# Completion semaphores for the stacked query and key operands: one per block and operand instead of one per block

A Trainium2 kernel in raw Bass, reviewed for correctness before it was run.

## The reference

~~~python
import numpy as np
import jax
import jax.numpy as jnp
def _softmax(x, axis=-1):
    return jax.nn.softmax(x, axis=axis)
def _gelu(x):
    return jax.nn.gelu(x, approximate=True)
def _silu(x):
    return jax.nn.silu(x)
def _sigmoid(x):
    return jax.nn.sigmoid(x)
def _layernorm(x, axis=-1, eps=1e-05):
    m = jnp.mean(x, axis=axis, keepdims=True)
    v = jnp.var(x, axis=axis, keepdims=True)
    return (x - m) / jnp.sqrt(v + eps)
def _scatter_add(tgt, idx, src, axis=0):
    return tgt.at[idx].add(src)
def _segment_sum(src, seg, n):
    return jax.ops.segment_sum(src, seg, n)
kernel_name = 'mk_adj_preln_d4_adj_r2_dd4dc1'
def setup_inputs(seed: int=0):
    np.random.seed(seed)
    _w = jnp.asarray
    def _rec_inputs():
        import jax
        import jax.numpy as jnp
        _gk = jax.random.key(seed)
        x = 7.22e-05 + 1 * jax.random.normal(jax.random.fold_in(_gk, 1), (16, 512, 256), jnp.float32)
        _a = jax.random.bernoulli(jax.random.fold_in(_gk, 2), 0.015625, (16, 512, 512))
        _a = jnp.logical_or(_a, jnp.swapaxes(_a, -1, -2))
        _a = jnp.logical_or(_a, jnp.eye(512, dtype=bool))
        adj = _a.astype(jnp.int32)
        return (x, adj)
    x, adj = _rec_inputs()
    def _L0_gnn_setup():
        import jax, jax.numpy as jnp
        import numpy as np
        NEG_INF = -1000000000.0
        ALPHA = 0.1
        key = jax.random.key(seed)
        k1, k2, k3, k4, k5 = jax.random.split(key, 5)
        B, N, Din, Dout = (8, 1024, 256, 256)
        features = jax.random.normal(k1, (B, N, Din), dtype=jnp.float32)
        graph = jax.random.randint(k2, (B, N, N), 0, 2, dtype=jnp.int64)
        lim_w = 1.414 * np.sqrt(6.0 / (Din + Dout))
        w = jax.random.uniform(k3, (Din, Dout), jnp.float32, -lim_w, lim_w)
        lim_a = 1.414 * np.sqrt(6.0 / (Dout + 1))
        a1 = jax.random.uniform(k4, (Dout, 1), jnp.float32, -lim_a, lim_a)
        a2 = jax.random.uniform(k5, (Dout, 1), jnp.float32, -lim_a, lim_a)
        return {'features': features, 'graph': graph, 'w': w, 'a1': a1, 'a2': a2}
    _L0_gnn_all = _L0_gnn_setup()
    _L0_gnn_in = {k: v for k, v in _L0_gnn_all.items() if k in ('w', 'a1', 'a2')}
    del _L0_gnn_all
    def _L1_gnn_setup():
        import jax, jax.numpy as jnp
        import numpy as np
        B, N, D = (8, 512, 256)
        NH = 8
        DK = D // NH
        key = jax.random.key(seed)
        ks = jax.random.split(key, 6)
        x = jax.random.normal(ks[0], (B, N, D), dtype=jnp.float32)
        adj = jax.random.randint(ks[1], (B, N, N), 0, 2, dtype=jnp.int32)
        adj = jnp.maximum(adj, jnp.eye(N, dtype=jnp.int32)[None])
        s = 1.0 / np.sqrt(D)
        Wq = jax.random.normal(ks[2], (D, D), dtype=jnp.float32) * s
        Wk = jax.random.normal(ks[3], (D, D), dtype=jnp.float32) * s
        Wv = jax.random.normal(ks[4], (D, D), dtype=jnp.float32) * s
        Wo = jax.random.normal(ks[5], (D, D), dtype=jnp.float32) * s
        return {'x': x, 'adj': adj, 'Wq': Wq, 'Wk': Wk, 'Wv': Wv, 'Wo': Wo}
    _L1_gnn_all = _L1_gnn_setup()
    _L1_gnn_in = {k: v for k, v in _L1_gnn_all.items() if k in ('Wq', 'Wk', 'Wv', 'Wo')}
    del _L1_gnn_all
    def _L2_gnn_setup():
        import jax, jax.numpy as jnp
        import numpy as np
        B, N, IN_DIM, OUT_DIM, H = (512, 128, 256, 256, 8)
        D = OUT_DIM // H
        key = jax.random.key(seed)
        k1, k2, k3, k4 = jax.random.split(key, 4)
        x = jax.random.normal(k1, (B, N, IN_DIM), dtype=jnp.float32)
        adj = jax.random.randint(k2, (B, N, N), 0, 2, dtype=jnp.int32)
        W = jax.random.normal(k3, (IN_DIM, OUT_DIM), dtype=jnp.float32) / np.sqrt(IN_DIM).astype(np.float32)
        a = jax.random.normal(k4, (H, 2 * D), dtype=jnp.float32) * 0.1
        return {'x': x, 'adj': adj, 'W': W, 'a': a}
    _L2_gnn_all = _L2_gnn_setup()
    _L2_gnn_in = {k: v for k, v in _L2_gnn_all.items() if k in ('W', 'a')}
    del _L2_gnn_all
    def _L3_gnn_setup():
        import jax, jax.numpy as jnp
        import numpy as np
        B, N, H, NH = (8, 512, 256, 8)
        DK = H // NH
        key = jax.random.key(seed)
        ks = jax.random.split(key, 6)
        x = jax.random.normal(ks[0], (B, N, H), dtype=jnp.float32)
        adj = jax.random.randint(ks[1], (B, N, N), 0, 2, dtype=jnp.int32)
        adj = jnp.maximum(adj, jnp.eye(N, dtype=jnp.int32)[None])
        s = 1.0 / np.sqrt(H)
        Wq = jax.random.normal(ks[2], (H, H), dtype=jnp.float32) * s
        Wk = jax.random.normal(ks[3], (H, H), dtype=jnp.float32) * s
        Wv = jax.random.normal(ks[4], (H, H), dtype=jnp.float32) * s
        Wg = jax.random.normal(ks[5], (H, 2 * H), dtype=jnp.float32) * (1.0 / np.sqrt(2 * H))
        bg = jnp.zeros((H,), dtype=jnp.float32)
        return {'x': x, 'adj': adj, 'Wq': Wq, 'Wk': Wk, 'Wv': Wv, 'Wg': Wg, 'bg': bg}
    _L3_gnn_all = _L3_gnn_setup()
    _L3_gnn_in = {k: v for k, v in _L3_gnn_all.items() if k in ('Wq', 'Wk', 'Wv', 'Wg', 'bg')}
    del _L3_gnn_all
    return {'x': x, 'adj': adj, 'L0_gnn_w': _L0_gnn_in['w'], 'L0_gnn_a1': _L0_gnn_in['a1'], 'L0_gnn_a2': _L0_gnn_in['a2'], 'L1_gnn_Wq': _L1_gnn_in['Wq'], 'L1_gnn_Wk': _L1_gnn_in['Wk'], 'L1_gnn_Wv': _L1_gnn_in['Wv'], 'L1_gnn_Wo': _L1_gnn_in['Wo'], 'L2_gnn_W': _L2_gnn_in['W'], 'L2_gnn_a': _L2_gnn_in['a'], 'L3_gnn_Wq': _L3_gnn_in['Wq'], 'L3_gnn_Wk': _L3_gnn_in['Wk'], 'L3_gnn_Wv': _L3_gnn_in['Wv'], 'L3_gnn_Wg': _L3_gnn_in['Wg'], 'L3_gnn_bg': _L3_gnn_in['bg']}
def reference(x, adj, L0_gnn_w, L0_gnn_a1, L0_gnn_a2, L1_gnn_Wq, L1_gnn_Wk, L1_gnn_Wv, L1_gnn_Wo, L2_gnn_W, L2_gnn_a, L3_gnn_Wq, L3_gnn_Wk, L3_gnn_Wv, L3_gnn_Wg, L3_gnn_bg):
    import jax
    import jax.numpy as jnp
    def _L0_gnn_ref(features, graph, w, a1, a2):
        import jax, jax.numpy as jnp
        import numpy as np
        NEG_INF = -1000000000.0
        ALPHA = 0.1
        hidden = jnp.einsum('bni,io->bno', features, w)
        s1 = hidden @ a1
        s2 = hidden @ a2
        e = jax.nn.leaky_relu(s1 + jnp.swapaxes(s2, 1, 2), negative_slope=ALPHA)
        e = jnp.where(graph == 0, NEG_INF, e)
        attn = jax.nn.softmax(e, axis=-1)
        h_prime = jnp.einsum('bij,bjo->bio', attn, hidden)
        return jax.nn.elu(h_prime)
    def _L1_gnn_ref(x, adj, Wq, Wk, Wv, Wo):
        import jax, jax.numpy as jnp
        import numpy as np
        B, N, D = (8, 512, 256)
        NH = 8
        DK = D // NH
        b, n, d = x.shape
        sqrt_dk = jnp.asarray(np.sqrt(DK), dtype=x.dtype)
        def heads(t):
            return t.reshape(b, n, NH, DK).transpose(0, 2, 1, 3)
        q = heads(x @ Wq)
        k = heads(x @ Wk)
        v = heads(x @ Wv)
        scores = jnp.einsum('bhnd,bhmd->bhnm', q, k) / sqrt_dk
        mask = adj.astype(bool)[:, None]
        scores = jnp.where(mask, scores, -jnp.inf)
        attn = jax.nn.softmax(scores, axis=-1)
        out = jnp.einsum('bhnm,bhmd->bhnd', attn, v)
        out = out.transpose(0, 2, 1, 3).reshape(b, n, d)
        return jax.nn.relu(out) @ Wo
    def _L2_gnn_ref(x, adj, W, a):
        import jax, jax.numpy as jnp
        import numpy as np
        B, N, IN_DIM, OUT_DIM, H = (512, 128, 256, 256, 8)
        D = OUT_DIM // H
        b, n, _ = x.shape
        h = (x @ W).reshape(b, n, H, D)
        a1, a2 = (a[:, :D], a[:, D:])
        s_i = jnp.einsum('bnhd,hd->bnh', h, a1)
        s_j = jnp.einsum('bnhd,hd->bnh', h, a2)
        e = s_i[:, :, None, :] + s_j[:, None, :, :]
        e = jax.nn.leaky_relu(e, negative_slope=0.2)
        mask = (adj != 0)[..., None]
        e = jnp.where(mask, e, -jnp.inf)
        alpha = jax.nn.softmax(e, axis=2)
        alpha = jnp.nan_to_num(alpha, nan=0.0)
        out = jnp.einsum('bijh,bjhd->bihd', alpha, h).reshape(b, n, OUT_DIM)
        return jax.nn.elu(out)
    def _L3_gnn_ref(x, adj, Wq, Wk, Wv, Wg, bg):
        import jax, jax.numpy as jnp
        import numpy as np
        B, N, H, NH = (8, 512, 256, 8)
        DK = H // NH
        b, n, h = x.shape
        q = (x @ Wq.T).reshape(b, n, NH, DK)
        k = (x @ Wk.T).reshape(b, n, NH, DK)
        v = (x @ Wv.T).reshape(b, n, NH, DK)
        scores = jnp.einsum('bqhd,bkhd->bhqk', q, k) / jnp.sqrt(jnp.float32(DK))
        mask = (adj != 0)[:, None, :, :]
        scores = jnp.where(mask, scores, -jnp.inf)
        attn = jax.nn.softmax(scores, axis=-1)
        c = jnp.einsum('bhqk,bkhd->bqhd', attn, v).reshape(b, n, h)
        gate = jax.nn.sigmoid(jnp.concatenate([c, x], axis=2) @ Wg.T + bg)
        return gate * x + (1.0 - gate) * c
    h = jnp.maximum(_layernorm(x, axis=-1), 0.0)
    x = x + _L0_gnn_ref(h, adj, L0_gnn_w, L0_gnn_a1, L0_gnn_a2)
    h = jnp.maximum(_layernorm(x, axis=-1), 0.0)
    x = x + _L1_gnn_ref(h, adj, L1_gnn_Wq, L1_gnn_Wk, L1_gnn_Wv, L1_gnn_Wo)
    h = jnp.maximum(_layernorm(x, axis=-1), 0.0)
    x = x + _L2_gnn_ref(h, adj, L2_gnn_W, L2_gnn_a)
    h = jnp.maximum(_layernorm(x, axis=-1), 0.0)
    x = x + _L3_gnn_ref(h, adj, L3_gnn_Wq, L3_gnn_Wk, L3_gnn_Wv, L3_gnn_Wg, L3_gnn_bg)
    return x
_drawn_inputs = setup_inputs
def setup_inputs(seed=0):
    import zlib
    import numpy as np
    out = dict(_drawn_inputs(seed))
    spreads = {'L3_gnn_bg': (0.0, 0.611)}
    factors = {'L2_gnn_a': 2.71, 'L3_gnn_Wq': 3.8, 'L3_gnn_Wk': 3.584}
    for name, (base, spread) in spreads.items():
        noise = np.random.default_rng([zlib.crc32(name.encode()), seed]).standard_normal(out[name].shape)
        drawn = base * np.exp(spread * noise) if base else spread * noise
        out[name] = jnp.asarray(drawn.astype(out[name].dtype))
    for name, factor in factors.items():
        out[name] = (out[name] * factor).astype(out[name].dtype)
    return out
~~~

## The kernel before

This version passed the check below.

Parts that the change does not touch are left out, as marked.

~~~python
from contextlib import ExitStack
import concourse.bass as bass
from concourse import mybir
F32 = mybir.dt.float32
F32R = mybir.dt.float32r
BF16 = mybir.dt.bfloat16
I32 = mybir.dt.int32
ALU = mybir.AluOpType
ACT = mybir.ActivationFunctionType
AX_X = mybir.AxisListType.X
P = 128
B, N, D = 16, 512, 256
H, DK = 8, 32
NT = N // P
DC = D // P
PAIRS = B // 2
EPS = 1e-5
MASKED = -1e30
BIG = 3.0e38
SCALE = float(DK) ** -0.5
SLOPE0, SLOPE2 = 0.1, 0.2
XW = DK + 1
VISITS = 8
LAG = 2
# ... lines 25 to 28 left out
def prepare(v):
# ... lines 30 to 33 left out
    if layer(v) == 2:
        return norm + [("rows", v), ("cols", v), ("vp", v, 0), ("vp", v, 1)]
    return norm + [("vp", v, 0), ("vp", v, 1), ("qk", v, 0, 0), ("qk", v, 0, 1)] \
        + ([("maskt", v, 0), ("maskt", v, 1)] if layer(v) == 1 else [])
def attend(v):
# ... lines 39 to 72 left out
def merge(main, side, start, end):
    out, done = [], 0
    for n, step in enumerate(main):
        while done < len(side) and n >= start + (end - start) * done / len(side):
            out.append(side[done])
            done += 1
        out.append(step)
    return out + side[done:]
def turn():
    out = []
    for v in range(VISITS):
# ... lines 84 to 86 left out
        if layer(v) in (1, 3):
            half = next(i for i, s in enumerate(main) if s == ("sc", v, 16))
            late = [("qk", v, 1, 0), ("qk", v, 1, 1)]
            first, second = main[:half], main[half:]
            k = next((i for i, s in enumerate(ahead) if s[0] in ("vp", "s2", "rows")), 0)
            out += merge(first, late + before + ahead[:k], 1, len(first))
            out += merge(second, ahead[k:], 3, len(second) - 1)
        else:
            out += merge(main, before + ahead, 1, len(main))
    return out + finish(VISITS - 1)
PROLOGUE = prepare(0)
TURN = turn()
TIMELINE = PROLOGUE + TURN
EVENTS = {
# ... lines 101 to 103 left out
    "s2": ["s2_made", "s2_ready"], "v0": ["v_made", "v_ready"], "vp": ["v_made", "v_ready"],
    "qk": ["qk_made", "hi_ready", "lo_ready"],
    "rows": ["rows_made", "rows_ready"], "cols": ["cols_made", "cols_ready"],
    "vx": ["vx_ready"], "mc": ["mc_ready"], "ms": ["ms_made", "ms_ready"],
# ... lines 108 to 124 left out
AT, PER, AHEAD = {}, {}, {}
# ... lines 126 to 133 left out
CREDIT = dict(PER)
MISC = ("ht", "s2", "v0", "vp", "qk", "rows", "cols", "maskt", "ms", "rb", "y", "cn", "gate")
MISC_LAST = {"ht": "ht_ready", "s2": "s2_ready", "v0": "v_ready", "vp": "v_ready", "qk": "lo_ready",
# ... lines 137 to 139 left out
misc_pro = [s for s in PROLOGUE if s[0] in MISC]
assert len(misc_turn) % 2 == 0
def build(nc, x_in, adj_in, w0, w0t, a12_in, wq1, wk1, wv1, wo1, w2, w2t, a_gat, wq3, wk3, wv3, wg3, bg, out):
    with ExitStack() as ctx:
        def sb(name, shape, dt=F32):
            return ctx.enter_context(nc.sbuf_tensor(name, shape, dt))
        def ps(name, shape, dt=F32):
            return ctx.enter_context(nc.psum_tensor(name, shape, dt))
        def sem(name):
            return ctx.enter_context(nc.semaphore(name))
# ... lines 150 to 161 left out
        nsj = [sb(f"nsj{g}", [P, NT, H]) for g in range(2)]
        adj = [sb(f"adj{i}", [P, N], I32) for i in range(2)]
        bn = sb("bn", [P, NT, 6])
        mv = sb("mv", [P, NT, 2])
        rstd = sb("rstd", [P, NT])
        vare = sb("vare", [P, NT])
        power = sb("power", [P, NT])
        hi = [sb(f"hi{i}", [P, N], F32R) for i in range(2)]
        lo = [sb(f"lo{i}", [P, N], F32R) for i in range(2)]
        stack = [[sb(f"stack_{'qk'[w]}{b}", [96, 4, N], F32R) for w in range(2)] for b in range(2)]
        moved = [sb(f"moved{i}", [P, N]) for i in range(4)]
        probs = [sb(f"probs{i}", [P, N]) for i in range(4)]
        shift = sb("shift", [P, 4 * H])
        sums = [sb(f"sums{i}", [P, 2, 4, 4]) for i in range(2)]
        rinv = sb("rinv", [P, 4, 4])
        probs_t = [sb(f"probs_t{i}", [P, 4, NT, 2 * P]) for i in range(2)]
        edges = [probs_t[0][:, 2 * i:2 * i + 2, :, :].rearrange("p a b c -> p (a b c)")
                 .rearrange("p (t n) -> p t n", t=NT) for i in range(2)]
        rb = sb("rb", [P, N])
        ot = sb("ot", [P, DC, N])
        vx = sb("vx", [P, NT, H, 2 * XW])
        msum = sb("msum", [P, NT, H, XW])
        part = [sb(f"part{i}", [P, NT, 2 * XW]) for i in range(2)]
        diff = sb("diff", [P, NT, XW])
        numer = sb("numer", [P, NT, H, XW])
        z = sb("z", [P, NT, D])
        ez = sb("ez", [P, NT, D])
        tanh = ez[:, 0:2, :]
        small = sb("small", [P, 4 * NT])
        w_s = {n: sb("w_" + n, [P, DC, D]) for n in ("q1", "k1", "v1", "o1", "2", "q3", "k3", "v3")}
        w0_s = sb("w0_s", [P, DC, D + 1])
        w0_2 = sb("w0_2", [P, DC, P])
        wg_s = sb("wg_s", [P, 4, D])
        wt_s = ez
        a12 = sb("a12", [P, DC, 2])
        adiag = sb("adiag", [P, DC, 40])
        wa = sb("wa", [P, DC, 40])
        bg_s = sb("bg_s", [1, D])
        ident = sb("ident", [P, P])
        ident_b = sb("ident_b", [P, P], BF16)
        ones = sb("ones", [1, P])
        pscore = [ps(f"pscore{i}", [P, N]) for i in range(2)]
        ptrans = [ps(f"ptrans{i}", [P, N]) for i in range(2)]
        pout = [ps(f"pout{i}", [P, N]) for i in range(2)]
        pmisc = [ps(f"pmisc{i}", [P, N]) for i in range(2)]
        pmisc_b = [p[:, :].bitcast(BF16) for p in pmisc]
        S = {e: sem("s_" + e) for e in sorted({e for s in TIMELINE for e in events_of(s)})}
        x_loaded = [sem(f"x_loaded{g}") for g in range(2)]
        adj_loaded = [sem(f"adj_loaded{i}") for i in range(2)]
        out_stored = [sem(f"out_stored{g}") for g in range(2)]
        stacked = [sem(f"stacked{b}") for b in range(2)]
        w_loaded = sem("w_loaded")
        credits = sem("credits")
        carried = sem("carried")
        setup_pool = sem("setup_pool")
        setup_pe = sem("setup_pe")
        setup_dve = sem("setup_dve")
        link_dve = sem("link_dve")
        link_act = sem("link_act")
        link_pool = sem("link_pool")
        class Walk:
            def __init__(self, eng, link=None):
                self.eng, self.link, self.linked, self.i, self.base = eng, link, 0, None, 0
            def at(self, event, step):
                here = TIMELINE_AT[self.place]
                n = AT[event, step] + 1
                if self.i is None:
                    return CREDIT[event] + n - PER[event] + AHEAD[event]
                if TURN_AT[step] > self.place - len(PROLOGUE):
                    n -= PER[event]
                return self.i * PER[event] + CREDIT[event] + AHEAD.get(event, 0) + n
            def wait(self, event, step, apart=False):
                value = self.at(event, step)
                (self.wait_apart if apart and self.i is not None else self.eng.wait_ge)(S[event], value)
            def wait_apart(self, semaphore, value):
                self.eng.wait_ge(semaphore, value)
                self.eng.sem_inc(carried, 1)
            def chain(self, instruction, apart=False):
                self.linked += 1
                instruction.then_inc(self.link, 1)
                turns = 0 if self.i is None else self.i * self.per
                (self.wait_apart if apart and self.i is not None else self.eng.wait_ge)(
                    self.link, turns + self.base + self.linked)
            def run(self, eng_loop, do, per=0):
                self.per = per
                for self.place, step in enumerate(PROLOGUE):
                    do(step)
                self.base, self.linked = self.linked, 0
                with eng_loop(0, PAIRS) as i:
                    self.i = i
                    for n, step in enumerate(TURN):
                        self.place = len(PROLOGUE) + n
                        do(step)
                assert self.linked == per, self.linked
        TURN_AT = {s: n for n, s in enumerate(TURN)}
        TIMELINE_AT = TIMELINE
        def misc_bank(w, step):
            seq = misc_pro if w.i is None else misc_turn
            n = seq.index(step)
            return n, n % 2
        def misc_free(w, step):
            n, bank = misc_bank(w, step)
            if w.i is None:
                if n >= 2:
                    w.wait(MISC_LAST[misc_pro[n - 2][0]], misc_pro[n - 2])
            else:
                last = misc_turn[n - 2]
                w.wait(MISC_LAST[last[0]], last)
                if n < 2:
                    w.wait(MISC_LAST[misc_pro[-1][0]], misc_pro[-1])
            return bank
        trs = [s for s in TURN if s[0] == "tr"]
        tr_at = {s: n for n, s in enumerate(trs)}
        scs = [s for s in TURN if s[0] in ("sc", "e")]
        sc_at = {s: n for n, s in enumerate(scs)}
        assert len(trs) % 4 == 0 and len(scs) % 4 == 0 and [s[1:] for s in trs] == [s[1:] for s in scs]
        moves = {s: "probst_by_" + mover(s) for s in trs}
        score_of = {s: ("sc" if layer(s[1]) in (1, 3) else "e",) + s[1:] for s in trs}
        def unpack(n):
            return n // 16, (n // 4) % 4, n % 4
        qks = [s for s in TURN if s[0] == "qk"]
        assert len(qks) % 2 == 0
        def adj_count(w, v, t):
            if w.i is None:
                return CREDIT_ADJ + t + 1
            return w.i * 2 * NT + CREDIT_ADJ + NT + (0 if graph(v) == 1 else NT) + t + 1
        CREDIT_ADJ = 2 * NT
        def last_scores(w, step):
            _, v, b, _ = step
            here = TURN_AT[step]
            mine = [s for s in scs if s[0] == "sc" and unpack(s[2])[0] == b]
            before = [s for s in mine if TURN_AT[s] < here]
            return before[-1] if before else mine[-1]
        def last_of(w, kind, step):
            mine = [s for s in TURN if s[0] == kind]
            before = [s for s in mine if TURN_AT[s] < TURN_AT[step]]
            return before[-1] if before else mine[-1]
        def stage_free(w, eng, step):
            n = qks.index(step)
            last = qks[n - 2]
            b = last[2]
            done = [s for s in qks if s[2] == b]
            count = 16 * 12 * (done.index(last) + 1)
            if w.i is None:
                return
            turns = w.i * (16 * 12 * len(done)) + 16
            if n - 2 < 0:
                return eng.wait_ge(stacked[b], turns)
            eng.wait_ge(stacked[b], turns + count)
        def move_probs_t(w, step, copy):
            _, v, n = step
            bank = tr_at[step] % 2
            w.wait("probst_made", step)
            if layer(v) == 0:
                if v == 0 and n < 2:
                    w.wait("out_made", ("pv", 7, 3))
                elif n >= 2:
                    w.wait("out_made", ("pv0", v, n - 2))
                else:
                    w.wait("out_made", ("pv0", 0, n + 2))
                dst = probs_t[1][:, n % 2, :, 0:P]
                src = ptrans[bank][:, :].rearrange("p (c q) -> p c q", c=NT)
                return copy(dst, src)
            b, t, head = unpack(n)
            buf = (n // 8) % 2
            if n % 8 < 2:
                if n // 8 >= 2:
                    w.wait("out_made", ("pv", v, n // 8 - 2))
                elif v % 2 == 1:
                    w.wait("out_made", ("pv", v - 1, n // 8 + 2))
                elif v == 2:
                    w.wait("out_made", ("pv0", 1, 3))
                else:
                    w.wait("pc_made", ("pc", v - 1, H - 1))
                    w.wait("out_made", ("pv", 3, 3))
            dst = probs_t[buf][:, head, :, (t % 2) * P:(t % 2 + 1) * P]
            return copy(dst, ptrans[bank][:, :].rearrange("p (c q) -> p c q", c=NT))
        block = ctx.enter_context(nc.Block())
        @block.sync
        def _(sp):
            for name, src in (("q1", wq1), ("k1", wk1), ("v1", wv1), ("o1", wo1), ("2", w2),
                              ("q3", wq3), ("k3", wk3), ("v3", wv3)):
                sp.dma_start(w_s[name][:, :, :], src.rearrange("(c p) n -> p c n", p=P)).then_inc(w_loaded, 16)
            sp.dma_start(w0_s[:, :, 0:D], w0.rearrange("(c p) n -> p c n", p=P)).then_inc(w_loaded, 16)
            sp.dma_start(wg_s[:, :, :], wg3.rearrange("(c p) n -> p c n", p=P)).then_inc(w_loaded, 16)
            sp.dma_start(wt_s[:, 0:2, :], w0t.rearrange("(c p) n -> p c n", p=P)).then_inc(w_loaded, 16)
            sp.dma_start(wt_s[:, 2:4, :], w2t.rearrange("(c p) n -> p c n", p=P)).then_inc(w_loaded, 16)
            sp.dma_start(a12[:, :, :], a12_in.rearrange("(c p) o -> p c o", p=P)).then_inc(w_loaded, 16)
            sp.dma_start(bg_s[:, :], bg.rearrange("(a n) -> a n", a=1)).then_inc(w_loaded, 16)
            sp.wait_ge(setup_pool, 1)
            for h in range(H):
                rows_h = slice(32 * (h % 4), 32 * (h % 4) + 32)
                sp.dma_start(adiag[rows_h, h // 4, h:h + 1],
                             a_gat[h, DK:2 * DK].rearrange("(p o) -> p o", o=1)).then_inc(w_loaded, 16)
                sp.dma_start(adiag[rows_h, h // 4, 32 + h:33 + h],
                             a_gat[h, 0:DK].rearrange("(p o) -> p o", o=1)).then_inc(w_loaded, 16)
            def load_x(index, g):
                sp.dma_start(x[g][:, :, :], x_in[index, :, :].rearrange("(t p) d -> p t d", p=P))\
                    .then_inc(x_loaded[g], 16)
            def do(step):
                kind, v = step[0], step[1]
                g = graph(v)
                if kind == "mask":
                    first = w.i is None
                    index = 0 if first else ((2 * w.i + 2) % B if g == 0 else 2 * w.i + 1)
                    for t in range(NT):
                        sp.wait_ge(S["adj_used"], adj_count(w, v, t - 2))
                        sp.dma_start(adj[t % 2][:, :], adj_in[index, t * P:(t + 1) * P, :])\
                            .then_inc(adj_loaded[t % 2], 16)
                if kind == "qk":
                    _, _, b, which = step
                    w.wait("hi_ready", step, apart=True)
                    w.wait("lo_ready", step, apart=True)
                    if not (w.i is None):
                        w.wait("scores_made", last_scores(w, step))
                    n = qks.index(step) % 2
                    parts = (hi, hi, lo) if which == 0 else (hi, lo, hi)
                    for r, src in enumerate(parts):
                        for head in range(4):
                            sp.dma_start(stack[b][which][32 * r:32 * r + 32, head, :].bitcast(F32),
                                         src[n][32 * head:32 * head + 32, :].bitcast(F32)).then_inc(stacked[b], 16)
                if kind == "gate" and step[2] == 1:
                    w.wait("y_ready", step)
                    where = 2 * w.i + g
                    sp.dma_start(out[where, :, :].rearrange("(t p) d -> p t d", p=P), hn[g][:, :, :])\
                        .then_inc(out_stored[g], 16)
                    load_x((2 * w.i + 2 + g) % B, g)
            load_x(0, 0)
            load_x(1, 1)
            sp.wait_ge(credits, 1)
            w = Walk(sp)
            w.run(sp.Fori, do)
            for g in range(2):
                sp.wait_ge(out_stored[g], 16 * (PAIRS + 1))
                sp.wait_ge(x_loaded[g], 16 * (PAIRS + 1))
        @block.gpsimd
        def _(pool):
            gp = nc.gpsimd
            for e in S:
                start = CREDIT_ADJ if e == "adj_used" else CREDIT[e]
                pool.sem_inc(S[e], start)
            for s in stacked + out_stored:
                pool.sem_inc(s, 16)
            pool.sem_inc(credits, 1)
            gp.memset(adiag[:, :, :], 0.0).then_inc(setup_pool, 1)
            gp.memset(ident[:, :], 0.0)
            gp.memset(ident_b[:, :], 0.0)
            gp.memset(power[:, :], -0.5)
            gp.memset(ones[:, :], 1.0).then_inc(setup_pool, 1)
            pool.wait_ge(setup_pool, 2)
            gp.affine_select(out=ident[:, :], in_=ident[:, :], compare_op=ALU.not_equal, fill=1.0,
                             base=0, pattern=[[-1, P]], channel_multiplier=1).then_inc(setup_pool, 1)
            gp.affine_select(out=ident_b[:, :], in_=ident_b[:, :], compare_op=ALU.not_equal, fill=1.0,
                             base=0, pattern=[[-1, P]], channel_multiplier=1).then_inc(setup_pool, 1)
            w = Walk(pool, link_pool)
            def do(step):
                kind, v = step[0], step[1]
                g = graph(v)
                if kind == "stats":
                    w.wait("stats_ready", step, apart=True)
                    w.chain(gp.tensor_scalar(vare[:, :], mv[:, :, 1], EPS, None, op0=ALU.add))
                    gp.tensor_tensor(rstd[:, :], vare[:, :], power[:, :], ALU.pow)\
                        .then_inc(S["rstd_ready"], 1)
                if kind == "pc":
                    h = step[2]
                    w.wait("pc_ready", step)
                    w.wait("head_ready", last_of(w, "pc", step))
                    w.wait("ms_ready", ("ms", v, NT - 1))
                    src = part[h % 2]
                    def col(t):
                        return t[g][:, :, h:h + 1].broadcast_to([P, NT, XW])
                    w.chain(gp.tensor_tensor(diff[:, :, :], msum[:, :, h, :], src[:, :, XW:2 * XW], ALU.subtract))
                    w.chain(gp.tensor_tensor(diff[:, :, :], diff[:, :, :], col(eb), ALU.mult))
                    w.chain(gp.tensor_tensor(numer[:, :, h, :], src[:, :, 0:XW], col(ea), ALU.mult))
                    gp.tensor_tensor(numer[:, :, h, :], numer[:, :, h, :], diff[:, :, :], ALU.add)\
                        .then_inc(S["head_ready"], 1)
            w.run(pool.Fori, do, per=sum({"stats": 1, "pc": 3}.get(s[0], 0) for s in TURN))
        @block.scalar
        def _(act):
            sc = nc.scalar
            w = Walk(act, link_act)
            act.wait_ge(credits, 1)
            def do(step):
                kind, v = step[0], step[1]
                g = graph(v)
                bank = misc_bank(w, step)[1] if kind in MISC else None
                if kind == "ht":
                    w.wait("ht_made", step)
                    sc.activation(ht[g][:, step[2], :], pmisc[bank][:, :], ACT.Relu).then_inc(S["ht_ready"], 1)
                if kind == "s2":
                    w.wait("s2_made", step)
                    sc.activation(s2b[g][:, :], pmisc[bank][:, :], ACT.Copy).then_inc(S["s2_ready"], 1)
# ... lines 454 to 457 left out
                if kind == "vp":
                    j = step[2]
                    w.wait("v_made", step)
                    sc.activation(val[g][:, 2 * j:2 * j + 2, 0:D],
                                  pmisc[bank][:, :].rearrange("p (t d) -> p t d", t=2), ACT.Copy)\
                        .then_inc(S["v_ready"], 1)
                if kind == "qk":
                    w.wait("qk_made", step)
                    n = qks.index(step) % 2
                    stage_free(w, act, step)
                    sc.activation(hi[n][:, :], pmisc[bank][:, :], ACT.Copy).then_inc(S["hi_ready"], 1)
# ... lines 469 to 502 left out
                if kind == "sc":
                    n = sc_at[step]
                    b, t, head = unpack(step[2])
                    w.wait("scores_moved", step)
                    probs_free(w, n)
                    sc.activation(probs[n % 4][:, :], moved[n % 4][:, :], ACT.Exp, scale=-1.0,
                                  bias=shift[:, step[2]:step[2] + 1],
                                  accum_out=sums[g][:, b, t, head:head + 1]).then_inc(S["probs_ready"], 1)
                if kind == "tr" and mover(step) == "act":
                    move_probs_t(w, step, lambda o, i: sc.activation(o, i, ACT.Copy))\
# ... lines 513 to 528 left out
        LINKS = {"stats": 1, "emax": 2, "e": 1, "rows": 2, "elu": 1, "gate": 1, "z2": 2, "pv0": 1, "rb": 1}
        @block.vector
        def _(dve):
# ... lines 532 to 542 left out
            def do(step):
                kind, v = step[0], step[1]
                g = graph(v)
                L = layer(v)
                bank = misc_bank(w, step)[1] if kind in MISC else None
                turns = 0 if w.i is None else w.i
                if kind == "mask":
                    for t in range(NT):
                        first = w.i is None
                        seen = (t // 2 + 1) if first else turns * 4 + 2 + (0 if g == 1 else 2) + t // 2 + 1
                        dve.wait_ge(adj_loaded[t % 2], 16 * seen)
                        ins = vec.tensor_scalar(mask[g][:, t, :], adj[t % 2][:, :], 0.0, MASKED,
                                                op0=ALU.is_equal, op1=ALU.mult)
                        ins.then_inc(S["adj_used"], 1)
                    w.eng.wait_ge(S["adj_used"], adj_count(w, v, NT - 1))
                    vec.memset(small[:, 15:16], 0.0).then_inc(S["mask_ready"], 1)
                if kind == "maskt":
# ... lines 560 to 577 left out
                if kind == "norm":
                    w.wait("rstd_ready", ("stats", v))
                    if L == 0:
                        if w.i is not None:
                            dve.wait_ge(out_stored[g], 16 * (w.i + (2 if g == 0 else 1)))
                    for t in range(NT):
                        ins = vec.tensor_scalar(hn[g][:, t, :], x[g][:, t, :], mv[:, t, 0:1], rstd[:, t:t + 1],
                                                op0=ALU.subtract, op1=ALU.mult)
                    ins.then_inc(S["normed"], 1)
                if kind == "qk":
                    n = qks.index(step) % 2
                    stage_free(w, dve, step)
                    w.wait("hi_ready", step)
# ... lines 591 to 625 left out
                if kind == "sc":
                    n = sc_at[step]
                    b, t, head = unpack(step[2])
                    if step[2] == 0:
                        w.wait("mask_ready", ("mask", g))
# ... lines 631 to 671 left out
                if kind == "vx":
# ... lines 673 to 675 left out
                    for t in range(NT):
                        src = val[g][:, t, 0:D].rearrange("p (h d) -> p h d", h=H)
                        for k, f in enumerate((fa, fb)):
                            c0 = k * XW
                            fac = f[g][:, t, :].rearrange("p (h o) -> p h o", o=1).broadcast_to([P, H, DK])
                            vec.tensor_tensor(vx[:, t, :, c0:c0 + DK], src, fac, ALU.mult)
                    for k, f in enumerate((fa, fb)):
                        ins = vec.tensor_copy(vx[:, :, :, k * XW + DK], f[g][:, :, :])
# ... lines 684 to 744 left out
        def _(pe):
            mm = nc.tensor.matmul
            w = Walk(pe)
            pe.wait_ge(w_loaded, 16 * (14 + 2 * H))
            pe.wait_ge(credits, 1)
            for c in range(DC):
                for o in range(DC):
# ... lines 752 to 757 left out
            last.then_inc(setup_pe, 1)
            pe.wait_ge(setup_dve, 4)
            pe.wait_ge(setup_pool, 4)
            def do(step):
                kind, v = step[0], step[1]
                g = graph(v)
                L = layer(v)
                bank = misc_free(w, step) if kind in MISC else None
                if kind == "ht":
# ... lines 767 to 771 left out
                    last.then_inc(S["ht_made"], 1)
                if kind in ("s2", "v0", "vp", "rows", "qk"):
                    w.wait("ht_ready", ("ht", v, 1))
                if kind == "s2":
                    for c in range(DC):
                        last = mm(pmisc[bank][:, :], w0_2[:, c, :], ht[g][:, c, :], start=c == 0, stop=c == DC - 1)
                    last.then_inc(S["s2_made"], 1)
                if kind == "v0":
                    t = step[2]
                    for c in range(DC):
                        last = mm(pmisc[bank][:, 0:D + 1], ht[g][:, c, P * t:P * t + P], w0_s[:, c, :],
                                  start=c == 0, stop=c == DC - 1)
                    last.then_inc(S["v_made"], 1)
                if kind == "vp":
                    wv = w_s[{1: "v1", 2: "2", 3: "v3"}[L]]
                    for k in range(2):
                        t = 2 * step[2] + k
                        for c in range(DC):
                            last = mm(pmisc[bank][:, D * k:D * k + D], ht[g][:, c, P * t:P * t + P], wv[:, c, :],
                                      start=c == 0, stop=c == DC - 1)
                    last.then_inc(S["v_made"], 1)
                if kind == "qk":
                    _, _, b, which = step
                    wp = w_s["qk"[which] + str(L)]
                    for c in range(DC):
                        last = mm(pmisc[bank][:, :], wp[:, c, P * b:P * b + P], ht[g][:, c, :],
                                  start=c == 0, stop=c == DC - 1)
                    last.then_inc(S["qk_made"], 1)
                if kind == "rows":
                    for c in range(DC):
                        last = mm(pmisc[bank][0:40, :], wa[:, c, :], ht[g][:, c, :], start=c == 0, stop=c == DC - 1)
                    last.then_inc(S["rows_made"], 1)
                if kind == "cols":
                    w.wait("rows_ready", ("rows", v), apart=True)
                    for t in range(NT):
                        last = nc.tensor.transpose(pmisc[bank][:, 40 * t:40 * t + 40],
                                                   rows[g][0:40, P * t:P * t + P], ident[0:40, 0:40])
                    last.then_inc(S["cols_made"], 1)
                if kind == "maskt":
                    j = step[2]
                    w.wait("mask_ready", ("mask", g))
                    for k in range(2):
                        for t in range(NT):
                            key = 2 * j + k
                            last = nc.tensor.transpose(pmisc_b[bank][:, N * k + P * t:N * k + P * t + P],
                                                       mask[g][:, t, P * key:P * key + P], ident_b[:, :])
                    last.then_inc(S["maskt_sums"], 1)
                if kind == "sc":
                    n = sc_at[step]
                    b, t, head = unpack(step[2])
                    if step[2] % 16 == 0:
                        blocks = [s for s in qks if s[2] == b]
                        seen = blocks.index(("qk", v, b, 1)) + 1
                        pe.wait_ge(stacked[b], w.i * (16 * 12 * len(blocks)) + 16 * 12 * seen + 16)
                    if step[2] >= 2:
                        w.wait("scores_moved", ("sc", v, step[2] - 2))
                    elif v % 2 == 1:
                        w.wait("scores_moved", ("sc", v - 1, 30 + step[2]))
                    else:
                        w.wait("scores_moved", ("sc", {2: 7, 6: 3}[v], 30 + step[2]))
                        w.wait("edges_ready", ("bc", 5, 6 + step[2]))
                    mm(pscore[n % 2][:, :], stack[b][0][:, head, P * t:P * t + P], stack[b][1][:, head, :],
                       start=True, stop=True).then_inc(S["scores_made"], 1)
                if kind == "tr":
                    at = tr_at[step]
                    w.wait("probs_ready", score_of[step])
                    last_tr = trs[at - 2]
                    w.wait(moves[last_tr], last_tr)
                    w.wait("pc_ready", ("pc", 5, H - 2 + at % 2))
                    for c in range(NT):
                        last = nc.tensor.transpose(ptrans[at % 2][:, P * c:P * c + P],
                                                   probs[sc_at[score_of[step]] % 4][:, P * c:P * c + P],
                                                   ident[:, :])
                    last.then_inc(S["probst_made"], 1)
                if kind == "pv0":
                    t = step[2]
                    w.wait(moves["tr", v, t], ("tr", v, t))
                    w.wait("v_ready", ("v0", v, NT - 1))
                    w.wait("ot_ready", ("no", 7, t % 2))
                    if t >= 2:
                        w.wait("z_ready", ("pv0", v, t - 2))
                    elif v == 1:
                        w.wait("z_ready", ("pv0", 0, t + 2))
                    for c in range(NT):
                        last = mm(pout[t % 2][:, 0:D], probs_t[1][:, t % 2, c, 0:P], val[g][:, c, 0:D],
                                  start=c == 0, stop=c == NT - 1)
                    last.then_inc(S["out_made"], 1)
                if kind == "pv":
                    quarter = step[2]
                    b, half = quarter // 2, quarter % 2
                    mine = [s for s in trs if s[1] == v and s[2] // 8 == quarter]
                    for last in {moves[s]: s for s in mine}.values():
                        w.wait(moves[last], last)
                    w.wait("v_ready", ("vp", v, 1))
                    if half == 0:
                        if v % 2 == 1:
                            w.wait("ot_ready", ("no", v - 1, b))
                        else:
                            w.wait("ot_ready", ("no", {2: 7, 6: 3}[v], b))
                            w.wait("z_ready", ("pv0", 1, 2 + b))
                    for c in range(NT):
                        for head in range(4):
                            col = DK * (4 * b + head)
                            last = mm(pout[b][32 * head:32 * head + 32, 2 * P * half:2 * P * (half + 1)],
                                      val[g][:, c, col:col + DK], probs_t[quarter % 2][:, head, c, :],
                                      start=c == 0, stop=c == NT - 1, skip_group_check=True)
                    last.then_inc(S["out_made"], 1)
# ... lines 879 to 901 left out
                if kind == "gate":
                    w.wait("ot_ready", ("no", v, 1))
                    for k in range(2):
# ... lines 905 to 907 left out
                        for c in range(4):
                            src = ot[:, c, P * t:P * t + P] if c < 2 else ht[g][:, c - 2, P * t:P * t + P]
                            last = mm(dst, src, wg_s[:, c, :], start=False, stop=c == 3)
                    last.then_inc(S["gate_made"], 1)
                if kind == "ms":
# ... lines 913 to 931 left out
                if kind == "pc":
# ... lines 933 to 938 left out
                    else:
                        w.wait(moves["tr", 3, 30 + h], ("tr", 3, 30 + h))
                    src = edges[(h + 1) % 2]
                    for t in range(NT):
                        for c in range(NT):
                            last = mm(ptrans[h % 2][:, 2 * XW * t:2 * XW * (t + 1)], src[:, c, P * t:P * t + P],
                                      vx[:, c, h, :], start=c == 0, stop=c == NT - 1)
                    last.then_inc(S["pc_made"], 1)
            w.run(pe.Fori, do)
def kernel(**inputs):
    import numpy as np
# ... lines 950 to 962 left out
    args = [nc.dram_tensor("in_" + n, a.shape, mybir.dt.from_np(a.dtype), kind="ExternalInput").ap()
            for n, a in arrays.items()]
    result = nc.dram_tensor("result", (B, N, D), F32, kind="ExternalOutput").ap()
# ... lines 966 to 969 left out
~~~

## The change

The score matmuls read split-precision query and key stacks that sync-queue DMAs assemble from the `hi` and `lo` staging tiles. The change gives each stack `stack[b][which]` its own completion semaphore, so the counts for queries and keys no longer share one total. The staging-reuse wait in `stage_free` then names exactly the transfer that last read the staging pair. TensorE waits for both stacks before the first score of a block.

~~~diff
--- before.py
+++ after.py
@@ -208,9 +208,9 @@
         S = {e: sem("s_" + e) for e in sorted({e for s in TIMELINE for e in events_of(s)})}
         x_loaded = [sem(f"x_loaded{g}") for g in range(2)]
         adj_loaded = [sem(f"adj_loaded{i}") for i in range(2)]
         out_stored = [sem(f"out_stored{g}") for g in range(2)]
-        stacked = [sem(f"stacked{b}") for b in range(2)]
+        stacked = [[sem(f"stacked_{'qk'[w]}{b}") for w in range(2)] for b in range(2)]
         w_loaded = sem("w_loaded")
         credits = sem("credits")
         carried = sem("carried")
         setup_pool = sem("setup_pool")
@@ -298,17 +298,17 @@
             return before[-1] if before else mine[-1]
         def stage_free(w, eng, step):
             n = qks.index(step)
             last = qks[n - 2]
-            b = last[2]
-            done = [s for s in qks if s[2] == b]
+            _, _, b, which = last
+            done = [s for s in qks if s[2:] == (b, which)]
             count = 16 * 12 * (done.index(last) + 1)
             if w.i is None:
                 return
             turns = w.i * (16 * 12 * len(done)) + 16
             if n - 2 < 0:
-                return eng.wait_ge(stacked[b], turns)
-            eng.wait_ge(stacked[b], turns + count)
+                return eng.wait_ge(stacked[b][which], turns)
+            eng.wait_ge(stacked[b][which], turns + count)
         def move_probs_t(w, step, copy):
             _, v, n = step
             bank = tr_at[step] % 2
             w.wait("probst_made", step)
@@ -378,9 +378,9 @@
                     parts = (hi, hi, lo) if which == 0 else (hi, lo, hi)
                     for r, src in enumerate(parts):
                         for head in range(4):
                             sp.dma_start(stack[b][which][32 * r:32 * r + 32, head, :].bitcast(F32),
-                                         src[n][32 * head:32 * head + 32, :].bitcast(F32)).then_inc(stacked[b], 16)
+                                         src[n][32 * head:32 * head + 32, :].bitcast(F32)).then_inc(stacked[b][which], 16)
                 if kind == "gate" and step[2] == 1:
                     w.wait("y_ready", step)
                     where = 2 * w.i + g
                     sp.dma_start(out[where, :, :].rearrange("(t p) d -> p t d", p=P), hn[g][:, :, :])\
@@ -399,9 +399,9 @@
             gp = nc.gpsimd
             for e in S:
                 start = CREDIT_ADJ if e == "adj_used" else CREDIT[e]
                 pool.sem_inc(S[e], start)
-            for s in stacked + out_stored:
+            for s in stacked[0] + stacked[1] + out_stored:
                 pool.sem_inc(s, 16)
             pool.sem_inc(credits, 1)
             gp.memset(adiag[:, :, :], 0.0).then_inc(setup_pool, 1)
             gp.memset(ident[:, :], 0.0)
@@ -819,11 +819,12 @@
                 if kind == "sc":
                     n = sc_at[step]
                     b, t, head = unpack(step[2])
                     if step[2] % 16 == 0:
-                        blocks = [s for s in qks if s[2] == b]
-                        seen = blocks.index(("qk", v, b, 1)) + 1
-                        pe.wait_ge(stacked[b], w.i * (16 * 12 * len(blocks)) + 16 * 12 * seen + 16)
+                        for which in range(2):
+                            same = [s for s in qks if s[2:] == (b, which)]
+                            seen = same.index(("qk", v, b, which)) + 1
+                            pe.wait_ge(stacked[b][which], w.i * (16 * 12 * len(same)) + 16 * 12 * seen + 16)
                     if step[2] >= 2:
                         w.wait("scores_moved", ("sc", v, step[2] - 2))
                     elif v % 2 == 1:
                         w.wait("scores_moved", ("sc", v - 1, 30 + step[2]))
~~~

## The check

The check is the build for the chip, then a run in the instruction-level simulator with its race detector on. The run must end, and the outputs must be finite and agree with the reference within bounds. The ways it can end:

A. it passes
B. a data race: two accesses to the same memory (SBUF, PSUM or DRAM) that nothing orders, a PSUM bank conflict among them
C. a semaphore race: a wait that different increments can meet, or an increment or clear that is not ordered with a wait and can change what the wait sees
D. deadlock or hang: instructions wait on each other for ever, whether the build finds the cycle, the simulator stops, or the run times out
E. NaN or inf turns up in an output or on the way
F. wrong values: finite, but they differ from the reference by more than the check allows
G. a read of memory that was never written or still holds another tile's data, or an access out of bounds
H. the build refuses the kernel: no space, an operand or instruction that the hardware rules do not allow, or a check of the builder such as low-precision accumulation
I. the chip stops the program with an error

## The review, before the run

**Counts per turn.** `qk` steps occur only for layers 1 and 3, visits 2, 3, 6 and 7; `prepare(0)` is a layer-0 prologue. That makes 16 per turn, in the order (v,0,0), (v,0,1), (v,1,0), (v,1,1). Each (b, which) pair occurs 4 times. Each step issues 3 parts × 4 heads = 12 DMAs of 16, so 192. A semaphore therefore gains 768 per turn over its initial 16, and ends at 16 + 8·768 = 6160.

**TensorE wait.** It is `w.i * (16 * 12 * len(same)) + 16 * 12 * seen + 16`, with `len(same)` = 4 and `seen` from 1 to 4. For v=6, i=2 this gives 1536 + 576 + 16 = 2128, exactly two whole turns plus three transfers. Both operands are waited for, and the later scores of the block follow in program order.

**Could later increments meet that wait?** The next transfer into the same stack waits for `w.wait("scores_made", last_scores(w, step))`. It is issued only after the last earlier score of that block, so the count cannot be filled early. The same wait keeps the DMA from overwriting a stack still being read.

**Staging reuse.** Step n writes `hi[n % 2]` and `lo[n % 2]`, which were last read by the DMAs of `qks[n-2]`. The operands alternate, so that step has the same `which`. `stage_free` takes `b, which` from `last` and waits on `stacked[b][which]` for all 12 of its DMAs. The next increment of that semaphore belongs to step n+2. Its DMAs wait for `hi_ready` and `lo_ready`, which ACT and DVE post after their own waits at step n. The count is unambiguous for both engines.

**DVE's read of `hi` against ACT's next write.** SP issues the DMAs only after `lo_ready`. ACT's wait on their completion therefore also covers DVE's read.

**Turn boundary.** For n = 0 and 1, `last` is (7,1,0) and (7,1,1), the final entries of their lists. The wait is i·768 + 16, which is all earlier turns and nothing from this one. At i = 0 it is 16, the initial credit.

**Ordering that the shared total gave and the split drops.** Formerly the wait for a key transfer also counted the query transfer of its block. The query transfer reads the other staging pair, which has its own wait at the neighbouring step. TensorE, the only reader needing both, now waits for both. Nothing else visible relies on the sum.

**Initial credit.** Pool runs `for s in stacked[0] + stacked[1] + out_stored` before `pool.sem_inc(credits, 1)`. All four semaphores receive 16. ACT, SP and PE visibly wait for `credits`; DVE's opening lines are not shown and the change does not touch them.

**DMA semantics.** The Trainium skill's "DMA: Bandwidth & Descriptors" warns that overlapping transfers on one semaphore can fill each other's counts. Separating query from key moves away from that hazard. The 12 DMAs within a step share a semaphore, but only their full total is awaited.

**Deadlock.** Step order on every engine is unchanged. Each new wait needs only transfers that the old total also needed, so no new cycle appears.

**Build.** Two more semaphores fit by the visible event list. `s[2:] == (b, which)` compares tuples correctly. Names do not collide, since the tensors are `stack_q0` and the semaphores `stacked_q0`. The comprehension's `w` does not leak. A block's first score gains one wait, giving up to four; `pv` can already place five before a matmul.

**Unchanged.** Shapes, dtypes, PSUM banks and arithmetic are as in the version that passed.

**Least trusted place.** This is the hidden text: a remaining `stacked[b]` there would now pass a list to `wait_ge` and stop the build. Every visible use is converted. After that comes `stage_free` at the turn boundary, whose numbers close.

A 90%, B 2%, C 3%, D 2%, E 0.3%, F 0.7%, G 0.3%, H 1.5%, I 0.2%

Forecast: A

## The result

The version passed the check.

## Why

The change splits two counters into four, so every wait must still name a total that only the right transfers can reach.

**Staging reuse.** ACT and DVE refill `hi[n % 2]` and `lo[n % 2]` after `stage_free`, which now waits on `stacked[b][which]` of `qks[n - 2]`. In the first loop trip, step `("qk", 2, 1, 0)` waits for `("qk", 2, 0, 0)`. Its count is 192, so the wait is for 208 on `stacked[0][0]`: 16 of credit and 12 transfers of 16. The next transfer that raises this semaphore is `("qk", 3, 0, 0)`. SP issues it only after `w.wait("hi_ready", step, apart=True)` and the same for `lo_ready`, which ACT and DVE post after they have passed the earlier wait. So 208 means that exactly those 12 transfers are done.

The earlier version also waited for 208 here, but on a total that the 12 transfers of `("qk", 2, 0, 1)` raised too. SP issues those without waiting for the query transfers to complete. That version passed.

**Turn boundary.** For the first two `qk` steps, `last` is `("qk", 7, 1, 0)` or `("qk", 7, 1, 1)`, and the wait is `turns`. With four entries per list this is 768·i + 16, which is every earlier turn. Had the multiplier of `w.i` still counted eight entries, the wait in the second trip would be 1552 where only 784 can arrive, and the kernel would hang.

**TensorE's reads.** `for which in range(2):` makes the first score of a block wait for both operands. Formerly one total covered both. Keeping only the query wait would have left the matmul's key read unordered with its DMA.

**Overwriting a stack.** `w.wait("scores_made", last_scores(w, step))` holds the next DMA until the last earlier score of that block is complete. It also keeps later increments from meeting TensorE's wait early.

**Credit.** `for s in stacked[0] + stacked[1] + out_stored` gives each of the four semaphores its 16. If one of block 0's pair were missed, the first wait of 208 on it could see at most 192. The next transfer of that stack waits for scores behind TensorE's wait of 208, so the kernel would hang. If one of block 1's pair were missed, the turn-boundary wait for 16 in the first trip would already see 0, and the transfers that raise it come behind that wait, so the kernel would hang there.

**Partial completions.** Each wait asks for the full multiple of 192 plus the credit. The 12 transfers that share a semaphore within a step therefore need no order among themselves.

The pass settles that the build accepted the kernel, including the left-out lines, and that the run raised no race and gave right values. It does not settle whether the change affects speed. The slips named above were not run.

## On a chip

The Trainium skill's "DMA: Bandwidth & Descriptors" says that a transfer's increments arrive engine by engine and that two transfers in flight on one semaphore can fill each other's count. Completion timing on a chip was not run.

## The review in hindsight

The forecast was right. The deciding step was "The next increment of that semaphore belongs to step n+2", followed by the check that step n+2's transfers need `hi_ready` and `lo_ready` posted after the wait at step n. This shows that no foreign increment can meet the staging wait. The turn-boundary count and the demand that TensorE wait for both operands closed two other places where this split could have broken.

One gap is real but small. The review says that the split "moves away from that hazard" without naming an old wait. Working out the 208 at `("qk", 2, 1, 0)` against two sets of 12 transfers would have shown that TensorE's wait for both comes first. The old TensorE wait had no ambiguity either, since the next transfer into the block was held back by `scores_made`.

## What to carry to other kernels

When one semaphore is split into several, recount every wait with the new number of increments per trip, carry the initial credit to each new semaphore, and give every reader that relied on the total a wait on each part. For each wait, find the next increment of the same semaphore and the line that keeps it from coming early. The Trainium skill's "DMA: Bandwidth & Descriptors" advises one semaphore per in-flight slot, because partial completions of a later DMA can fill an earlier one's count. Without the race detector, a simulator pass of a shared count does not prove it unambiguous.
